# A change to a kernel

A Trainium2 kernel in raw Bass. Each change is traced through the code before it is run; then its result is given, and at the end why.

## The inputs

From the reference program:

~~~python
kernel_name = 'mk_xattn_ffn_d2_seqx_r4_003c7b'
~~~

The reference program's inputs, by name, type and shape:

~~~text
x: float32 [16, 112, 256]
ctx_512: float32 [16, 375, 128]
L0_xattn_Wq: float32 [256, 256]
L0_xattn_Wkv: float32 [512, 128]
L0_xattn_Wo: float32 [256, 256]
L0_ffn_router_w: float32 [8, 256]
L0_ffn_w1: float32 [8, 512, 256]
L0_ffn_b1: float32 [8, 512]
L0_ffn_w2: float32 [8, 256, 512]
L0_ffn_b2: float32 [8, 256]
L1_xattn_ln1_g: float32 [256]
L1_xattn_ln1_b: float32 [256]
L1_xattn_ln2_g: float32 [256]
L1_xattn_ln2_b: float32 [256]
L1_xattn_a1_wq: float32 [16, 256, 32]
L1_xattn_a1_wk: float32 [16, 256, 32]
L1_xattn_a1_wv: float32 [16, 256, 32]
L1_xattn_a1_li1_w: float32 [512, 256]
L1_xattn_a1_li1_b: float32 [256]
L1_xattn_a1_lnx_g: float32 [256]
L1_xattn_a1_lnx_b: float32 [256]
L1_xattn_a1_lny_g: float32 [256]
L1_xattn_a1_lny_b: float32 [256]
L1_xattn_a1_ln3_g: float32 [256]
L1_xattn_a1_ln3_b: float32 [256]
L1_xattn_a1_li2_w: float32 [256, 1024]
L1_xattn_a1_li2_b: float32 [1024]
L1_xattn_a1_li3_w: float32 [1024, 256]
L1_xattn_a1_li3_b: float32 [256]
L1_xattn_a2_wq: float32 [16, 256, 32]
L1_xattn_a2_wk: float32 [16, 128, 32]
L1_xattn_a2_wv: float32 [16, 128, 32]
L1_xattn_a2_li1_w: float32 [512, 256]
L1_xattn_a2_li1_b: float32 [256]
L1_xattn_a2_lnx_g: float32 [256]
L1_xattn_a2_lnx_b: float32 [256]
L1_xattn_a2_lny_g: float32 [128]
L1_xattn_a2_lny_b: float32 [128]
L1_xattn_a2_ln3_g: float32 [256]
L1_xattn_a2_ln3_b: float32 [256]
L1_xattn_a2_li2_w: float32 [256, 1024]
L1_xattn_a2_li2_b: float32 [1024]
L1_xattn_a2_li3_w: float32 [1024, 256]
L1_xattn_a2_li3_b: float32 [256]
L1_ffn_Wg: float32 [256, 8]
L1_ffn_w1: float32 [256, 1024]
L1_ffn_w2: float32 [1024, 256]
~~~

## The kernel

This version passes the check below. Parts that the changes do not touch are left out, as marked.

~~~python
from contextlib import ExitStack
import numpy as np
import concourse.bass as bass
from concourse import mybir
from concourse.alu_op_type import AluOpType as ALU
F32 = mybir.dt.float32
U32 = mybir.dt.uint32
ACT = mybir.ActivationFunctionType
AX = mybir.AxisListType
P = 128
B, S, C = 16, 112, 256
L, D = 375, 128
# ... lines 13 to 15 left out
H = 16
EPS = 1e-5
class Counter:
    def __init__(self, nc, name, per=1, step=1, items=B, follows=None):
        self.sem = follows.sem if follows else nc.alloc_semaphore(name)
        self.base = follows.base + follows.items * follows.per * follows.step if follows else 0
        self.per, self.step, self.items = per, step, items
    def __call__(self, item, k=None):
        return self.sem, self.value(item, k)
    def due(self, item, k=None):
        value = self.value(item, k)
        return not isinstance(value, int) or value > self.base
    def value(self, item, k=None):
        return item * (self.per * self.step) + (self.base + (self.per if k is None else k) * self.step)
def pipelined(eng, body, items, ahead=0, behind=0, peel=0):
    first, last = behind + 1, items - max(ahead, peel)
    if last - first < 2:
        first = last = items
    for it in range(-ahead, first):
        body(it)
    if last > first:
        with eng.Fori(first, last) as it:
            body(it)
    for it in range(last, items + behind):
        body(it)
def has(item, items=B):
# ... lines 42 to 47 stand in the diff
    def before(self, index, item):
        it = item - self.jobs[index][0]
        for back in range(1, 2 * len(self.jobs) + 1):
            wrap, at = divmod(index - back, len(self.jobs))
            distance, counter, k = self.jobs[at]
            other = it + distance if wrap == 0 else it + (wrap + distance)
            if has(other, self.items):
                return counter, other, k
        return None
def constants():
    p = np.arange(P)
    parts = dict(
        ident=np.eye(P), ones=np.ones((P, P)),
        mask0=(p[:, None] // 16 % 2 == np.arange(2)[None, :]) * (16.0 ** -0.5),
        mask1=(p[:, None] // 32 == np.arange(4)[None, :]) * (32.0 ** -0.5),
        before=(p[:, None] < p[None, :]) * 1.0,
        after=(p[:, None] > p[None, :S]) * 1.0,
        powm=np.full((P, 1), -0.5), eps=np.full((P, 1), EPS),
        iota=np.tile(np.arange(40.0), (P, 1)),
        down=np.tile(E - np.arange(float(E)), (P, 1)),
        region=np.tile(float(ROOM) * np.arange(E), (P, 1)),
        steps=np.tile(float(P) * np.arange(B * S // P), (P, 1)))
# ... lines 70 to 82 left out
FB = F1 // P
GB = 4
GROUPS = B // GB
GS = GB * S
CONST_AT, CONST = constants()
COLS = [("a1_lnx_g", 2), ("a1_lnx_b", 2), ("a1_lny_g", 2), ("a1_lny_b", 2), ("a1_ln3_g", 2), ("a1_ln3_b", 2),
        ("a1_li2_b", 8), ("a2_lnx_g", 2), ("a2_lnx_b", 2), ("a2_lny_g", 1), ("a2_lny_b", 1), ("a2_ln3_g", 2),
        ("a2_ln3_b", 2), ("a2_li2_b", 8)]
# ... lines 91 to 104 left out
def program(nc, t, out):
    te, ve, ae, ge, se = nc.tensor, nc.vector, nc.scalar, nc.gpsimd, nc.sync
    with ExitStack() as ctx:
# ... lines 108 to 123 left out
        sums = sb("sums", [S, B * H])
        rsum = sb("rsum", [S, H])
        nmax = sb("nmax", [S, H])
# ... lines 127 to 138 left out
        class Ring:
            def __init__(self, **jobs):
                assert len(jobs) % 3 == 0
                self.at = {name: n for n, name in enumerate(jobs)}
                self.turns = [Turns(B, list(jobs.values())[i::3]) for i in range(3)]
            def bank(self, name):
                return psum[:, 4 + self.at[name] % 3, :]
            def place(self, name, b):
                n = self.at[name]
                last = self.turns[n % 3].before(n // 3, b)
                if last:
                    te.wait_ge(*last[0](*last[1:]))
# ... lines 151 to 158 left out
        def pool_gate():
            ge.tensor_tensor(junk2[:, word("gpsimd")], k["eps"][0:1, :], k["eps"][0:1, :], ALU.add)
        class Norm:
            def __init__(self, tag, rows_=S, blocks=1, follows=None):
                self.rows, self.blocks = rows_, blocks
                self.buf = sb(tag + "_stat", [rows_, blocks * 10])
                b = self.buf
                self.sixes = b[:, 0:6 * blocks].rearrange("p (n s) -> p n s", n=blocks)
                self.mv = b[:, 6 * blocks:8 * blocks].rearrange("p (n s) -> p n s", n=blocks)
                self.veps, self.rstd = b[:, 8 * blocks:9 * blocks], b[:, 9 * blocks:10 * blocks]
                c = lambda name, per=1: Counter(nc, tag + "_" + name, per,
                                                follows=follows and follows.counters[name])
                self.counters = dict(bn=c("bn"), mv=c("mv"), rs=c("rs", 2), xh=c("xh"))
                self.c_bn, self.c_mv, self.c_rs, self.c_xh = self.counters.values()
# ... lines 173 to 188 left out
            def power(self, b):
                r, n = self.rows, self.blocks
                ge.wait_ge(*self.c_mv(b))
                ge.tensor_tensor(self.veps, self.mv[:, :, 1], k["eps"][0:r, :].broadcast_to([r, n]),
                                 ALU.add).then_inc(self.c_rs.sem, 1)
# ... lines 194 to 213 left out
        class Cross:
            def __init__(self, tag, dh, wq, wk, wv, by_act, ctx_step=16, follows=None):
                self.BY_ACT, self.dh, self.wq, self.wk, self.wv = by_act, dh, wq, wk, wv
                self.ways = 32 // dh
                self.chunks = n = H * dh // P
                (self.Q, self.KT, self.Vx, self.PT, self.xh, self.xT, self.OT, self.ctxT, self.cx, self.cxh,
                 self.Rs) = carve(
                    work, (P, 4, S), (P, n, L), (LK, 2000), (LK, 2, 12, S), (S, C), (P, CB, S), (P, n, S),
                    (P, L), (LK, NK, D), (LK, NK, D), (P, 512))
                self.V = self.Vx[:, 0:4 * NK * P].rearrange("p (c n m) -> p c n m", c=4, n=NK)
                (self.Pr,) = carve(wa1[:, 3072:6072], (S, 8, L))
                self.RT = self.Rs[:, 0:n * S].rearrange("p (c s) -> p c s", c=n)
                self.counters = {}
                def c(name, per=1, step=1):
                    old = follows.counters[name] if follows and name in follows.counters else None
                    self.counters[name] = Counter(nc, tag + "_" + name, per, step, follows=old)
                    return self.counters[name]
                self.c = c
                self.ctx = c("ctx", 1, ctx_step)
                self.xt, self.xtv, self.qp, self.q = c("xt"), c("xtv"), c("qp", 2), c("q", 2)
                self.kp, self.kt, self.vp, self.v = (c(x, n) for x in ("kp", "kt", "vp", "v"))
                self.s, self.mx, self.e = c("s", 8), c("mx", 8), c("e", H)
                self.tr, self.pv = c("tr", 12), c("pv", 4)
                self.ptv, self.pta = c("ptv", 12 - len(self.BY_ACT)), c("pta", len(self.BY_ACT))
                self.rcp, self.sp, self.ro, self.rv, self.on = c("rcp"), c("sp"), c("ro"), c("rv"), c("on")
# ... lines 239 to 261 left out
            def numerators(self, b, p):
# ... lines 263 to 265 left out
                for i in range(2):
                    r = 2 * (p % 2) + i
                    ae.activation(self.Pr[:, 2 * (p % 4) + i, :], psS[0:S, r, 0:L], ACT.Exp,
                                  bias=nmax[:, 2 * p + i:2 * p + i + 1],
                                  accum_out=sums[:, bass.ds(b * H + self.head(p // 2, r), 1)]).then_inc(self.e.sem, 1)
# ... lines 271 to 333 left out
            def reciprocals(self, b):
# ... lines 335 to 337 left out
                ve.reciprocal(rsum[:, :], sums[:, bass.ds(b * H, H)]).then_inc(self.rcp.sem, 1)
            def spread_reciprocals(self, b):
# ... lines 340 to 343 left out
                ge.tensor_copy(self.Rs[0:S, 0:H * self.dh].rearrange("p (h d) -> p h d", h=H),
                               rsum[:, :].unsqueeze(2).broadcast_to([S, H, self.dh])).then_inc(self.sp.sem, 1)
# ... lines 346 to 392 left out
        def add_residual0(b, bank):
            ve.wait_ge(*wo_p(b))
            ve.tensor_tensor(X[:, b, :], bank[0:S, 0:C], X[:, b, :], ALU.add).then_inc(res0.sem, 1)
# ... lines 396 to 425 left out
        def pick(b, which):
# ... lines 427 to 429 left out
            m, src = ((m_1, lg), (m_2, lg_2))[which]
            n = 5 * which
            if which == 0:
# ... lines 433 to 436 left out
            step(n + 2, ve.scalar_tensor_tensor(cand0, src, m, k["down"][0:S, :], ALU.is_equal, ALU.mult))
            step(n + 3, ve.tensor_reduce(cm0, cand0, AX.X, ALU.max))
            step(n + 4, ve.tensor_tensor(both[:, which, :], cand0, cm0.broadcast_to([S, E]), ALU.is_equal))
            if which == 0:
                step(n + 5, ve.scalar_tensor_tensor(lg_2, both[:, 0, :], -3.0e38, lg, ALU.mult, ALU.add))
            else:
                step(n + 5, ve.tensor_tensor(chosen, both[:, 0, :], both[:, 1, :], ALU.add))
# ... lines 444 to 448 left out
        def assign_slots(b, bank):
# ... lines 450 to 453 left out
            step(1, ve.tensor_tensor(pos0, bank[0:S, 0:E], next_slot, ALU.add))
            step(2, ve.tensor_tensor(next_slot, bank[0:S, E:2 * E], next_slot, ALU.add))
            step(3, ve.tensor_tensor(prod0, both, pos0.unsqueeze(1).broadcast_to([S, TOP, E]), ALU.mult))
            step(4, ve.tensor_reduce(posk0, prod0, AX.X, ALU.add))
# ... lines 458 to 484 left out
        def a0_tensor(it):
            if is_first(it + 1):
# ... lines 487 to 543 left out
        def a0_vector(it):
            for g in range(4):
# ... lines 546 to 548 left out
                if g == 0 and has(it + 1):
                    if is_first(it + 1):
                        ve.wait_ge(*s_x(0))
                    if is_first(it):
# ... lines 553 to 605 left out
        def a0_sync(it):
# ... lines 607 to 610 left out
            if is_first(it + 1):
# ... lines 612 to 617 left out
        class Chain:
            def __init__(self, tag, eng):
                self.c, self.n, self.eng = Counter(nc, tag), 0, eng
# ... lines 621 to 635 left out
        def top_two(step):
            iota8 = k["iota"][0:S, 0:E].unsqueeze(1).broadcast_to([S, B, E])
            src = LG[:, :, :]
            for m, oh in ((m1, oh1), (m2, oh2)):
                step(ve.tensor_reduce(m, src, AX.X, ALU.max))
                step(ve.tensor_tensor(eq, src, over_e(m), ALU.is_equal))
                step(ve.scalar_tensor_tensor(cand, eq, -100.0, iota8, ALU.mult, ALU.add))
                step(ve.tensor_reduce(cm, cand, AX.X, ALU.min))
                step(ve.tensor_tensor(oh, cand, over_e(cm), ALU.is_equal))
                if oh is oh1:
                    step(ve.scalar_tensor_tensor(lg2, oh1, -3.0e38, LG[:, :, :], ALU.mult, ALU.add))
                    src = lg2
        def route_vector():
# ... lines 649 to 658 left out
            step(ve.tensor_reduce(nt, over, AX.X, ALU.add))
            step(ve.tensor_tensor_scan(ntc, k["ones"][0:S, 0:E], nt, 0.0, ALU.mult, ALU.add))
            step(ve.tensor_tensor(past, k["iota"][0:1, :].unsqueeze(2).broadcast_to([1, 40, E]),
                                  ntc[0:1, :].unsqueeze(1).broadcast_to([1, 40, E]), ALU.is_ge))
            step(ve.tensor_reduce(eidf, past, AX.X, ALU.add))
            step(ve.tensor_tensor(past_nt, past, nt[0:1, :].unsqueeze(1).broadcast_to([1, 40, E]), ALU.mult))
            step(ve.tensor_reduce(done_, past_nt, AX.X, ALU.add))
            step(ve.tensor_tensor(row, k["iota"][0:1, :], done_, ALU.subtract))
            step(ve.tensor_scalar(row, row, float(P), None, ALU.mult))
            step(ve.scalar_tensor_tensor(row, eidf, float(ROOM), row, ALU.mult, ALU.add))
# ... lines 669 to 674 left out
            step(ve.scalar_tensor_tensor(gap, start, -float(P), k["region"][0:S, :], ALU.mult, ALU.add))
# ... lines 676 to 679 left out
            step(ve.tensor_reduce(off, in_gap, AX.X, ALU.add))
# ... lines 681 to 683 left out
            step(ve.tensor_scalar(p12[:, 0, :], p12[:, 1, :], 1.0, None, ALU.add))
# ... lines 685 to 695 left out
        XA, XO, hT, hid, wq2, wk2, wv2, a2_li1, a2_li2, a2_li3, f1w, f2w = carve(
            arena, (S, B, C), (S, B, C), (P, CB, B * S), (P, FB, GS), (P, CB, 512), (P, 1, 512), (P, 1, 512),
            (P, 4, C), (P, CB, F1), (P, FB, C), (P, CB, F1), (P, FB, C))
        wq1, wk1, wv1, a1_li1, a1_li2, a1_li3 = carve(
            wa1, (P, CB, 512), (P, CB, 512), (P, CB, 512), (P, 4, C), (P, CB, F1), (P, FB, C))
# ... lines 701 to 712 left out
        def m_load(j, r, it):
            at = tile_row(j)
            if isinstance(j, int) and j == 0:
# ... lines 716 to 734 left out
        def m_weights(j, r, it):
            e = expert(ve, j)
            if isinstance(j, int) and j == 0:
# ... lines 738 to 751 left out
        def m_gelu(j, r, it):
# ... lines 753 to 756 left out
            for fb in range(F0 // P):
                ins = ae.activation(hT_[:, r, fb, :], psH[:, r, fb * P:(fb + 1) * P], ACT.Gelu,
                                    bias=b1e[:, e, fb:fb + 1])
# ... lines 760 to 769 left out
        def m_bias_down(j, r, it):
# ... lines 771 to 774 left out
            ve.tensor_tensor(yg[:, r, :], psY[:, 0:C], b2e[:, e, :], ALU.add).then_inc(m_yg.sem, 1)
# ... lines 776 to 788 left out
        def moe_sync(it):
            if is_first(it):
# ... lines 791 to 827 left out
        def gather(b):
            if isinstance(b, int) and b == 0:
# ... lines 830 to 841 left out
        def combine(b):
            for n in range(TOP):
# ... lines 844 to 847 left out
                ve.scalar_tensor_tensor(X[:, b, :], yk[:, n, :], p12[:, n, bass.ds(b, 1)], X[:, b, :],
                                        ALU.mult, ALU.add).then_inc(c_cmb.sem, 1)
        HB = 512 // P
        XH = lambda cb: slice(cb * P, (cb + 1) * P)
        class Residual:
            def __init__(self, tag, norm, xb, scaled, ln, pre):
                self.norm, self.xb, self.ln, self.pre = norm, xb, ln, pre
                self.xs = scaled
                self.xa, self.fin = Counter(nc, tag + "_xa", 3), Counter(nc, tag + "_fin", 3 if pre == "a2" else 2)
            def affine(self, b):
                if is_first(b):
# ... lines 859 to 863 left out
                ge.tensor_tensor(XA[:, b, :], self.xs, rows[self.ln + "_b"], ALU.add).then_inc(self.xa.sem, 1)
                ge.wait_ge(*self.xa(b, 2))
                pool_gate()
                ge.tensor_tensor(XO[:, b, :], XA[:, b, :], rows[self.pre + "_li1_b"], ALU.add).then_inc(self.xa.sem, 1)
            def finish(self, b, norm3):
                ge.wait_ge(*norm3.c_xh(b))
                pool_gate()
                ge.tensor_tensor(XO[:, b, :], XO[:, b, :], XA[:, b, :], ALU.add).then_inc(self.fin.sem, 1)
                ge.wait_ge(*self.fin(b, 1))
                pool_gate()
                ge.tensor_tensor(XO[:, b, :], XO[:, b, :], rows[self.pre + "_li3_b"], ALU.add).then_inc(self.fin.sem, 1)
                if self.pre == "a2":
                    ge.wait_ge(*self.fin(b, 2))
                    pool_gate()
                    ge.tensor_tensor(XO[:, b, :], XO[:, b, :], X[:, b, :], ALU.add).then_inc(self.fin.sem, 1)
        def affine_copy(dst, src, g, b_, cb):
            return ae.activation(dst, src, ACT.Identity, bias=b_[:, cb:cb + 1], scale=g[:, cb:cb + 1])
# ... lines 881 to 883 left out
        nA, nB, nC, nD = Norm("nA", follows=n0), Norm("nB", follows=nr), Norm("nC"), Norm("nD")
# ... lines 885 to 901 left out
        def u_exp(b, g):
# ... lines 903 to 905 left out
            for i in range(4):
                h = 4 * g + i
                ins = ae.activation(Pr1[:, g % 2, i * S:(i + 1) * S], psS[0:S, g % 2, i * S:(i + 1) * S], ACT.Exp,
                                    bias=nmax[:, h:h + 1], accum_out=sums[:, bass.ds(b * H + h, 1)])
# ... lines 910 to 923 left out
                             k["after"][0:S, :].unsqueeze(1).broadcast_to([S, 4, S]), ALU.mult).then_inc(u_pt.sem, 1)
# ... lines 925 to 935 left out
        def u_recip(b):
# ... lines 937 to 939 left out
            ve.reciprocal(rsum[:, :], sums[:, bass.ds(b * H, H)]).then_inc(u_rcp.sem, 1)
        def u_divide(b):
# ... lines 942 to 945 left out
            ve.tensor_tensor(On1.rearrange("p (h d) -> p h d", h=H), psO[0:S, :].rearrange("p (h d) -> p h d", h=H),
                             rsum[:, :].unsqueeze(2).broadcast_to([S, H, 32]), ALU.mult).then_inc(u_on.sem, 1)
# ... lines 948 to 996 left out
        def add_out(li, res, counter):
            def action(b, bank=psM):
                ve.wait_ge(*li(b))
                ve.wait_ge(*res.xa(b))
                ve.tensor_tensor(XO[:, b, :], bank[0:S, 0:C], XO[:, b, :], ALU.add).then_inc(counter.sem, 1)
# ... lines 1002 to 1023 left out
        def bank_free1(bank, n, b):
            last = turns1[bank].before(n, b)
            if last:
                te.wait_ge(*last[0](*last[1:]))
# ... lines 1028 to 1114 left out
                if g == 3 and has(it - 1):
                    ve.wait_ge(*u_xo(it - 1))
                    nD.statistics(it - 1, XO[:, it - 1, :])
                if g == 3 and has(it + 2):
                    ve.wait_ge(*r1.xa(it + 2, 2))
                    nC.statistics(it + 2, XA[:, it + 2, :])
                if g == 3 and has(it - 1):
                    if u_ht.due(it - 2):
                        ve.wait_ge(*u_ht(it - 2))
                    nD.apply(it - 1, XO[:, it - 1, :], xh3)
        def a1_gpsimd(it):
            if has(it + 2):
                nA.power(it + 2)
            if has(it + 3):
                gather(it + 3)
            if has(it + 2):
                nB.power(it + 2)
                r1.affine(it + 2)
            if has(it - 1):
                nD.power(it - 1)
            if has(it + 2):
                nC.power(it + 2)
# ... lines 1137 to 1143 stand in the diff
                    (("h", FB, B // GB), ("gl", FB, B // GB), ("y", GB, B // GB), ("done", 1, B)), old)]
                self.h, self.gl, self.y, self.done = self.counters
            def up(self, g, f):
                if f == 0:
                    if self.ready.due(g * GB + GB - 1):
                        te.wait_ge(*self.ready(g * GB + GB - 1))
                if self.gl.due(g, f + 1 - 4):
                    te.wait_ge(*self.gl(g, f + 1 - 4))
                for cb in range(CB):
                    ins = te.matmul(psS[:, f % 4, 0:GS], self.w1[:, cb, XH(f)], hT[:, cb, bass.ds(g * GS, GS)],
                                    start=cb == 0, stop=cb == CB - 1)
                ins.then_inc(self.h.sem, 1)
            def act(self, g, f):
                ae.wait_ge(*self.h(g, f + 1))
                if f == 0:
                    if self.y.due(g - 1):
                        ae.wait_ge(*self.y(g - 1))
                if self.bias is None:
                    ins = ae.activation(hid[:, f, :], psS[:, f % 4, 0:GS], self.func)
                else:
                    ins = ae.activation(hid[:, f, :], psS[:, f % 4, 0:GS], self.func, bias=self.bias[:, f:f + 1])
                ins.then_inc(self.gl.sem, 1)
            def down(self, g, q):
                if q == 0:
                    te.wait_ge(*self.gl(g))
                if self.done.due(g * GB + q - 2):
                    te.wait_ge(*self.done(g * GB + q - 2))
                for f in range(FB):
                    ins = te.matmul(psT[0:S, q % 2, 0:C], hid[:, f, q * S:(q + 1) * S], self.w2[:, f, :],
                                    start=f == 0, stop=f == FB - 1)
                ins.then_inc(self.y.sem, 1)
            def add(self, g, q):
                ve.wait_ge(*self.y(g, q + 1))
# ... lines 1177 to 1190 stand in the diff
            return ve.tensor_tensor(XO[:, b, :], y, XO[:, b, :], ALU.add)
        f_1 = FeedForward("f1", a1_li2, k["a1_li2_b"], a1_li3, ACT.Gelu, u_htv, add_f1)
        x2 = Cross("a2", 32, wq2, wk2, wv2, [2, 5, 8, 11], ctx_step=1, follows=x0)
        nE, nF, nG = (Norm(n, follows=old) for n, old in (("nE", nA), ("nF", nB), ("nG", nC)))
        nX = Norm("nX", LK, NK, follows=nD)
        xb2, xh4, xs2 = carve(wa1, (S, C), (S, C), (S, C))
        r2 = Residual("r2", nE, xb2, xs2, "ln2", "a2")
        s_cx = Counter(nc, "cx", 1, 16)
        v_li, v_xo, v_ht, v_htv, v_ct = (Counter(nc, "a2_" + n, follows=old) for n, old in (
            ("li", u_li), ("xo", u_xo), ("ht", u_ht), ("htv", u_htv), ("ct", u_xt)))
        def transpose_rows2(b, bank):
            te.wait_ge(*nF.c_xh(b))
            transpose_blocks(x2.xh, CB, S, bank).then_inc(x2.xt.sem, 1)
        def copy_rows2(b, bank):
            ae.wait_ge(*x2.xt(b))
            for cb in range(CB):
                ins = affine_copy(x2.xT[:, cb, :], bank[:, cb * S:(cb + 1) * S], k["a2_lnx_g"], k["a2_lnx_b"], cb)
            ins.then_inc(x2.xtv.sem, 1)
        def copy_queries2(b, half, bank):
            ve.wait_ge(*x2.qp(b, half + 1))
            if x2.s.due(b - 1, 4 * (half + 1)):
                ve.wait_ge(*x2.s(b - 1, 4 * (half + 1)))
# ... lines 1213 to 1227 left out
        ring2 = Ring(t9=(-1, *x2.third(9)), q1=(0, x2.q, 2), t10=(-1, *x2.third(10)), v1=(0, x2.v, 2),
                     t11=(-1, *x2.third(11)), r=(-1, x2.rv, 1), k2=(0, x2.kt, 3), h=(-2, v_htv, 1),
# ... lines 1230 to 1237 left out
        transpose_h2, copy_h2 = transpose_h(nG, xh4, v_ht), copy_h(v_ht, "a2", v_htv)
        def rows2_statistics(b):
            if isinstance(b, int):
                ve.wait_ge(*f_1.done(b))
            nE.statistics(b, XO[:, b, :])
        def ctx_statistics(b):
            ve.wait_ge(*s_cx(b))
            nX.statistics(b, x2.cx)
        def rows2_apply(b):
            if r2.xa.due(b - 1, 1):
                ve.wait_ge(*r2.xa(b - 1, 1))
            nE.apply(b, XO[:, b, :], xb2)
        def rows2_again(b):
            ve.wait_ge(*r2.xa(b, 2))
            nF.statistics(b, XA[:, b, :])
        def queries2_apply(b):
            if x2.xt.due(b - 1):
                ve.wait_ge(*x2.xt(b - 1))
            nF.apply(b, XA[:, b, :], x2.xh)
        def ctx_apply(b):
            if v_ct.due(b - 1):
                ve.wait_ge(*v_ct(b - 1))
# ... lines 1260 to 1265 stand in the diff
                te.wait_ge(*f_1.done(B - 1))
            for g in range(4):
                bt, gt = quads_back(it, g, 1)
                bv, gv = quads_back(it, g, 2)
                if has(it):
                    x2.scores(it, 2 * g)
# ... lines 1272 to 1277 stand in the diff
                    x2.queries(it, 1, ring2.place("q1", it))
                if g == 1 and has(it):
# ... lines 1280 to 1285 stand in the diff
                    transpose_third(x2, ring2, bt, 3 * gt + 1)
                if g == 0 and has(it):
                    x2.values(it, 1, ring2.place("v1", it))
                if g == 1 and has(it):
                    x2.values(it, 3, ring2.place("v3", it))
                if g == 2 and has(it + 1):
                    transpose_rows2(it + 1, ring2.place("x", it + 1))
                if g == 3 and has(it + 1):
# ... lines 1294 to 1299 stand in the diff
                    x2.keys(it, 2, ring2.place("k2", it))
                if g == 0 and has(it - 2):
                    transpose_h2(it - 2, ring2.place("h", it - 2))
                if g == 1 and has(it):
                    x2.keys(it, 3, ring2.place("k3", it))
                if g == 1 and has(it + 1):
                    transpose_ctx(it + 1, ring2.place("ctx", it + 1))
                if g == 2 and has(it + 1):
                    x2.keys(it + 1, 0, ring2.place("k0", it + 1))
                if g == 3 and has(it + 1):
                    x2.keys(it + 1, 1, ring2.place("k1", it + 1))
# ... lines 1311 to 1326 stand in the diff
                    copy_ctx(it + 1, ring2.bank("ctx"))
                if g == 3 and has(it + 1):
                    copy_rows2(it + 1, ring2.bank("x"))
                    x2.copy_keys(it + 1, 0, ring2.bank("k0"))
                if has(it):
                    x2.numerators(it, 2 * g)
                    x2.numerators(it, 2 * g + 1)
        def a2_vector(it):
            for g in range(4):
                bt, gt = quads_back(it, g, 1)
                if g == 0 and has(it - 1):
                    x2.reciprocals(it - 1)
                if g == 2 and later(it + 1):
                    queries2_apply(it + 1)
                if has(it):
                    x2.row_max(it, 2 * g)
                    x2.row_max(it, 2 * g + 1)
                if has(bt):
                    copy_third(x2, ring2, bt, 3 * gt)
                if g == 0 and has(it):
                    copy_queries2(it, 1, ring2.bank("q1"))
                if g == 1 and has(it):
# ... lines 1349 to 1390 left out
        def a2_sync(it):
            if has(it + 1):
                if is_first(it + 1):
                    se.wait_ge(*f_1.y(0, 1))
# ... lines 1395 to 1397 left out
        def last_group(g):
            return isinstance(g, int) and g == GROUPS - 1
        def f1_tensor(g):
            for f in range(FB):
                f_1.tensor_up(g, f)
            for q in range(GB):
                if has(g, GROUPS):
                    f_1.down(g, q)
        def f1_scalar(g):
            for f in range(FB):
                f_1.scalar_act(g, f)
            f_1.scalar_ahead(g)
        def f1_vector(g):
            if last_group(g):
                rows2_statistics(0)
                ctx_statistics(0)
                rows2_apply(0)
                rows2_again(0)
                queries2_apply(0)
                ctx_apply(0)
            for q in range(GB):
                if has(g, GROUPS):
                    f_1.add(g, q)
        def f1_gpsimd(g):
            if last_group(g):
                nE.power(0)
                nX.power(0)
                r2.affine(0)
                nF.power(0)
# ... lines 1427 to 1433 stand in the diff
        def transpose_g(b):
            te.wait_ge(*nH.c_xh(b))
            if g_tv.due(b - 1):
                te.wait_ge(*g_tv(b - 1))
            transpose_blocks(xr, CB, S).then_inc(g_t.sem, 1)
        def copy_g_static(b):
            ve.wait_ge(*g_t(b))
            ve.wait_ge(*g_ta(b))
            if g_l.due(b - 1):
                ve.wait_ge(*g_l(b - 1))
            ve.tensor_copy(xTr, psum_rows(CB, S)).then_inc(g_tv.sem, 1)
        def copy_g(b):
            ae.wait_ge(*g_t(b))
            ae.activation(hT[:, :, bass.ds(b * S, S)], psum_rows(CB, S), ACT.Copy).then_inc(g_ta.sem, 1)
        def logits_g(b):
            te.wait_ge(*g_tv(b))
            if g_lv.due(b - 1):
                te.wait_ge(*g_lv(b - 1))
            for cb in range(CB):
                ins = te.matmul(psO[0:S, 0:E], xTr[:, cb, :], wg[:, cb, :], start=cb == 0, stop=cb == CB - 1)
            ins.then_inc(g_l.sem, 1)
        def copy_logits_g(b):
            ve.wait_ge(*g_l(b))
            ve.tensor_copy(LG[:, b, :], psO[0:S, 0:E]).then_inc(g_lv.sem, 1)
        def router_statistics(b):
            ve.wait_ge(*f_2.done(b))
            nH.statistics(b, X[:, b, :])
        def router_apply(b):
            if g_t.due(b - 1):
# ... lines 1463 to 1492 stand in the diff
                    if f == 2 * q + 1 and has(g - 1, GROUPS):
                        router_apply((g - 1) * GB + q)
                    if f == 2 * q + 3 and has(g - 1, GROUPS):
# ... lines 1496 to 1501 stand in the diff
                    nH.power((g - 1) * GB + q)
        gate_w = sb("gate_w", [S, B])
        c_gd, c_ge = Counter(nc, "gd"), Counter(nc, "ge")
        gchain = Chain("gating", ve)
        g_e, = carve(work[:, 8000:9000], (S, B, E))
        g_den, g_1, g_2 = carve(work[:, 9000:10000], *[(S, B)] * 3)
        def gating_vector():
            def step(ins):
                gchain(ins)
                gchain.settle()
            if g_lv.due(B - 1):
                ve.wait_ge(*g_lv(B - 1))
            top_two(step)
            ve.tensor_tensor(g_e, LG[:, :, :], over_e(m1), ALU.subtract).then_inc(c_gd.sem, 1)
            ve.wait_ge(c_ge.sem, 1)
            step(ve.tensor_reduce(g_den, g_e, AX.X, ALU.add))
            step(ve.reciprocal(g_den, g_den))
            step(ve.tensor_tensor(g_e, g_e, over_e(g_den), ALU.mult))
            for oh, dst in ((oh1, g_1), (oh2, g_2)):
                step(ve.tensor_tensor(prod, oh, g_e, ALU.mult))
                step(ve.tensor_reduce(dst, prod, AX.X, ALU.add))
            step(ve.tensor_tensor(g_den, g_1, g_2, ALU.add))
            step(ve.tensor_scalar(g_den, g_den, float(np.finfo(np.float32).eps), None, ALU.max))
            step(ve.reciprocal(g_den, g_den))
            step(ve.tensor_tensor(g_1, g_1, g_den, ALU.mult))
            step(ve.tensor_tensor(g_2, g_2, g_den, ALU.mult))
            step(ve.tensor_tensor(gate_w[:, :], g_1, g_2, ALU.add))
        def gating_scalar():
            ae.wait_ge(c_gd.sem, 1)
# ... lines 1531 to 1537 stand in the diff
                    b = g * GB + q
                    se.wait_ge(*f_3.done(b))
                    se.dma_start(out[b, :, :], X[:, b, :]).then_inc(s_out.sem, 16)
        def f3_tensor(g):
            for f in range(FB):
                f_3.tensor_up(g, f)
            for q in range(GB):
                if has(g, GROUPS):
                    f_3.down(g, q)
        def f3_scalar(g):
            for f in range(FB):
                if f == 4 and is_first(g):
                    gating_scalar()
                f_3.scalar_act(g, f)
            f_3.scalar_ahead(g)
        def f3_vector(g):
            for q in range(GB):
                if has(g, GROUPS):
                    f_3.add(g, q)
        with nc.Block() as block:
            @block.sync
            def _(eng):
                dma = lambda dst, src, c_: eng.dma_start(dst, src).then_inc(c_.sem, 16)
# ... lines 1561 to 1569 left out
                pipelined(eng, a0_sync, B, ahead=1)
# ... lines 1571 to 1580 left out
                pipelined(eng, moe_sync, TILES // R, ahead=1, behind=1)
                eng.wait_ge(*c_cmb(B - 1))
                for n, dst in (("a2_wq", wq2), ("a2_wk", wk2), ("a2_wv", wv2), ("a2_li1", a2_li1), ("a2_li2", a2_li2),
                               ("a2_li3", a2_li3), ("f1", f1w), ("f2", f2w), ("wg", wg[:, :, :])):
                    dma(dst, blocks(t[n]), s_wa2)
                pipelined(eng, a2_sync, B, ahead=1)
                pipelined(eng, f3_sync, GROUPS)
                eng.wait_ge(*s_out(0))
            @block.tensor
            def _(eng):
                eng.wait_ge(*s_const(0))
                pipelined(eng, a0_tensor, B, ahead=1, behind=2)
                eng.wait_ge(c_idx.sem, 1)
                pipelined(eng, moe_tensor, TILES // R, ahead=1, behind=1)
                eng.wait_ge(*s_wa1(0))
                pipelined(eng, a1_tensor, B, ahead=1, behind=2)
                pipelined(eng, f1_tensor, GROUPS, ahead=1, peel=1)
                pipelined(eng, a2_tensor, B, ahead=1, behind=2)
                pipelined(eng, f2_tensor, GROUPS, ahead=1, behind=1)
                pipelined(eng, f3_tensor, GROUPS, ahead=1)
            @block.scalar
            def _(eng):
                eng.wait_ge(*s_const(0))
                pipelined(eng, a0_scalar, B, ahead=1, behind=2)
                zero_tails(eng, range(1, E, 2))
                route_scalar()
                pipelined(eng, moe_scalar, TILES // R, ahead=1)
                pipelined(eng, a1_scalar, B, ahead=1, behind=2)
                pipelined(eng, f1_scalar, GROUPS, ahead=1, peel=1)
                pipelined(eng, a2_scalar, B, ahead=1, behind=2)
                pipelined(eng, f2_scalar, GROUPS, ahead=1, behind=1)
                pipelined(eng, f3_scalar, GROUPS, ahead=1)
            @block.vector
            def _(eng):
                ve.memset(zeros, 0.0).then_inc(c_zero.sem, 1)
                ve.memset(x0.V, 0.0).then_inc(c_vz.sem, 1)
                eng.wait_ge(*s_const(0))
                ve.tensor_copy(next_slot, k["region"][0:S, :]).then_inc(c_zero.sem, 1)
                ve.wait_ge(c_zero.sem, 2)
                ve.wait_ge(c_vz.sem, 1)
                pipelined(eng, a0_vector, B, ahead=1, behind=2)
                route_vector()
                pipelined(eng, moe_vector, TILES // R, ahead=1, behind=1)
                pipelined(eng, a1_vector, B, ahead=2, behind=1)
                pipelined(eng, f1_vector, GROUPS, peel=1)
                pipelined(eng, a2_vector, B, ahead=1, behind=1, peel=2)
                pipelined(eng, f2_vector, GROUPS, behind=1)
                gating_vector()
                pipelined(eng, f3_vector, GROUPS)
            @block.gpsimd
            def _(eng):
                eng.wait_ge(*s_const(0))
                pipelined(eng, a0_gpsimd, B, ahead=1, behind=2)
                pipelined(eng, a1_gpsimd, B, ahead=3, behind=1)
                pipelined(eng, f1_gpsimd, GROUPS, peel=1)
                pipelined(eng, a2_gpsimd, B, ahead=1, behind=1, peel=2)
                pipelined(eng, f2_gpsimd, GROUPS, behind=1)
def layout(i):
    a = {n: np.asarray(v) for n, v in i.items()}
    T = lambda x, *axes: np.ascontiguousarray(np.transpose(x, axes) if axes else x.T)
    g = {n[9:]: v for n, v in a.items() if n.startswith("L1_xattn_")}
    cols = np.concatenate([T(g[n].reshape(w, P)) for n, w in COLS], 1)
    heads = lambda w: T(w, 1, 0, 2).reshape(w.shape[1], H * w.shape[2])
    d = dict(x=a["x"], const=CONST, cols=cols, rows=np.stack([g[n] for n in ROWS]),
             ctx=a["ctx_512"], ctxT=T(a["ctx_512"], 0, 2, 1),
             wq0=T(a["L0_xattn_Wq"]), wkv0=T(a["L0_xattn_Wkv"]), wo0=T(a["L0_xattn_Wo"]),
             rw=T(a["L0_ffn_router_w"]), w1e=T(a["L0_ffn_w1"], 0, 2, 1), w2e=T(a["L0_ffn_w2"], 0, 2, 1),
             b1e=T(a["L0_ffn_b1"].reshape(E, F0 // P, P), 2, 0, 1), b2e=a["L0_ffn_b2"],
             wg=a["L1_ffn_Wg"], f1=a["L1_ffn_w1"], f2=a["L1_ffn_w2"])
    for p in ("a1", "a2"):
        for n in ("wq", "wk", "wv"):
            d[f"{p}_{n}"] = heads(g[f"{p}_{n}"])
# ... lines 1653 to 1667 left out
~~~

## The check

Each version is built for the chip and then run in the instruction-level simulator with its race detector on. The run must end, and the outputs must be finite and agree with the reference within bounds. A version can fail by a data race, a semaphore race, a deadlock, NaN or inf, wrong values, a read of memory that it has not written, or a refusal by the build. The simulator fills memory that was never written with NaN and refuses most reads of bytes that still belong to an earlier tile.

## Change 1, to the kernel above

~~~diff
--- before.py
+++ after.py
@@ -42,6 +42,8 @@
     return not isinstance(item, int) or 0 <= item < items
 def is_first(item):
     return isinstance(item, int) and item == 0
+def is_item(item, which):
+    return isinstance(item, int) and item == which
 class Turns:
     def __init__(self, items, jobs):
         self.items, self.jobs = items, jobs
@@ -1137,7 +1139,8 @@
             if has(it - 1):
                 r1.finish(it - 1, nD)
         class FeedForward:
-            def __init__(self, tag, w1, bias, w2, func, ready, add, follows=None):
+            def __init__(self, tag, w1, bias, w2, func, ready, add, follows=None, early=0):
+                self.early = early
                 self.w1, self.bias, self.w2, self.func, self.ready, self.post = w1, bias, w2, func, ready, add
                 old = follows.counters if follows else [None] * 4
                 self.counters = [Counter(nc, f"{tag}_{name}", per, 1, items, o) for (name, per, items), o in zip(
@@ -1177,14 +1180,14 @@
                 self.post(g * GB + q, psT[0:S, q % 2, 0:C]).then_inc(self.done.sem, 1)
             def tensor_up(self, g, f):
                 d, f = (0, f + 2) if f + 2 < FB else (1, f + 2 - FB)
-                if has(g + d, GROUPS):
+                if has(g + d, GROUPS) and not (is_first(g + d) and f < self.early):
                     self.up(g + d, f)
             def scalar_act(self, g, f):
-                if f + 2 < FB and has(g, GROUPS):
+                if f + 2 < FB and has(g, GROUPS) and not (is_first(g) and f + 2 < self.early):
                     self.act(g, f + 2)
             def scalar_ahead(self, g):
                 for f in range(2):
-                    if has(g + 1, GROUPS):
+                    if has(g + 1, GROUPS) and not (is_first(g + 1) and f < self.early):
                         self.act(g + 1, f)
         def add_f1(b, y):
             ve.wait_ge(*r1.fin(b))
@@ -1260,6 +1263,14 @@
             nX.apply(b, x2.cx, x2.cxh)
         def later(b):
             return has(b) and not is_first(b)
+        def early_up2(it, which, f):
+            if is_item(it, which):
+                if f < 4:
+                    te.wait_ge(*x2.e(B - 1, H - 3 + f))
+                f_2.up(0, f)
+        def early_act2(it, which, f):
+            if is_item(it, which):
+                f_2.act(0, f)
         def a2_tensor(it):
             if is_first(it + 1):
                 te.wait_ge(*s_wa2(0))
@@ -1272,6 +1283,10 @@
                     x2.scores(it, 2 * g + 1)
                 if has(bv):
                     x2.weigh_values(bv, gv)
+                if g == 0:
+                    early_up2(it, B, 0)
+                if g == 1:
+                    early_up2(it, B, 2)
                 if has(bt):
                     transpose_third(x2, ring2, bt, 3 * gt)
                 if g == 0 and has(it):
@@ -1280,6 +1295,9 @@
                     x2.values(it, 2, ring2.place("v2", it))
                 if g == 2 and has(it - 1):
                     li2(it - 1, ring2.place("out", it - 1))
+                if g == 2:
+                    early_up2(it, B, 3)
+                    early_up2(it, B, 4)
                 if g == 3 and has(it + 1):
                     x2.values(it + 1, 0, ring2.place("v0", it + 1))
                 if has(bt):
@@ -1294,6 +1312,8 @@
                     x2.queries(it + 1, 0, ring2.place("q0", it + 1))
                 if has(bt):
                     transpose_third(x2, ring2, bt, 3 * gt + 2)
+                if g == 0:
+                    early_up2(it, B, 1)
                 if g == 0 and has(it - 1):
                     x2.transpose_reciprocals(it - 1, ring2.place("r", it - 1))
                 if g == 0 and has(it):
@@ -1311,16 +1331,25 @@
         def a2_scalar(it):
             for g in range(4):
                 bl, gl_ = quads_back(it, g, 2)
+                if g == 1:
+                    early_act2(it, B, 0)
                 if has(bl):
                     copy_third(x2, ring2, bl, 3 * gl_ + 2)
                 if g == 0 and has(it):
                     x2.copy_keys(it, 1, ring2.bank("k1"))
                 if g == 1 and has(it - 1):
                     x2.copy_reciprocals(it - 1, ring2.bank("r"))
+                if g == 1:
+                    early_act2(it, B, 1)
                 if g == 1 and has(it):
                     x2.copy_keys(it, 2, ring2.bank("k2"))
+                if g == 1:
+                    early_act2(it, B + 1, 4)
                 if g == 1 and has(it - 2):
                     copy_h2(it - 2, ring2.bank("h"))
+                if g == 1:
+                    early_act2(it, B, 2)
+                    early_act2(it, B, 3)
                 if g == 2 and has(it):
                     x2.copy_keys(it, 3, ring2.bank("k3"))
                 if g == 2 and has(it + 1):
@@ -1427,7 +1456,7 @@
         def add_f2(b, y):
             ve.wait_ge(*r2.fin(b))
             return ve.tensor_tensor(X[:, b, :], y, XO[:, b, :], ALU.add)
-        f_2 = FeedForward("f2", a2_li2, k["a2_li2_b"], a2_li3, ACT.Gelu, v_htv, add_f2, f_1)
+        f_2 = FeedForward("f2", a2_li2, k["a2_li2_b"], a2_li3, ACT.Gelu, v_htv, add_f2, f_1, early=5)
         nH = Norm("nH", follows=nE)
         g_t, g_tv, g_ta, g_l, g_lv = (Counter(nc, "g_" + n, follows=old) for n, old in (
             ("t", rt), ("tv", rtv), ("ta", u_rcp), ("l", rl), ("lv", rlv)))
@@ -1463,30 +1492,67 @@
                 ve.wait_ge(*g_t(b - 1))
             nH.apply(b, X[:, b, :], xr)
         def f2_tensor(g):
-            for f in range(FB + GB):
-                if f >= FB and has(g, GROUPS):
-                    f_2.down(g, f - FB)
+            if is_item(g, GROUPS):
+                f_3.up(0, 0)
+                transpose_g(B - 1)
+                logits_g(B - 2)
+                f_3.up(0, 1)
+                logits_g(B - 1)
+                f_3.up(0, 2)
+                return
+            for f in range(FB):
                 for q in range(GB):
                     if f == 2 * q + 2 and has(g - 1, GROUPS):
                         transpose_g((g - 1) * GB + q)
                     if f == 2 * q + 4 and has(g - 1, GROUPS):
                         logits_g((g - 1) * GB + q)
-                if f < FB:
-                    f_2.tensor_up(g, f)
+                f_2.tensor_up(g, f)
+            last = is_item(g, GROUPS - 1)
+            for q in range(GB):
+                if has(g, GROUPS):
+                    f_2.down(g, q)
+                if q == 0 and has(g - 1, GROUPS):
+                    transpose_g(g * GB - 1)
+                    logits_g(g * GB - 2)
+                if q == 2 and has(g - 1, GROUPS):
+                    logits_g(g * GB - 1)
+                if last and q > 0:
+                    transpose_g(g * GB + q - 1)
+                if last and q > 1:
+                    logits_g(g * GB + q - 2)
         def f2_scalar(g):
+            if is_item(g, GROUPS):
+                f_3.act(0, 0)
+                copy_g(B - 1)
+                f_3.act(0, 1)
+                f_3.act(0, 2)
+                return
             for f in range(FB):
                 for q in range(GB):
                     if f == 2 * q + 2 and has(g - 1, GROUPS):
                         copy_g((g - 1) * GB + q)
                 f_2.scalar_act(g, f)
-            for q in range(GB):
-                if FB == 2 * q + 2 and has(g - 1, GROUPS):
-                    copy_g((g - 1) * GB + q)
+            if has(g - 1, GROUPS):
+                copy_g(g * GB - 1)
             f_2.scalar_ahead(g)
+            if is_item(g, GROUPS - 1):
+                for q in range(GB - 1):
+                    copy_g(g * GB + q)
         def f2_vector(g):
+            if is_item(g, GROUPS):
+                router_apply(B - 1)
+                copy_g_static(B - 2)
+                copy_logits_g(B - 3)
+                copy_g_static(B - 1)
+                copy_logits_g(B - 2)
+                copy_logits_g(B - 1)
+                return
+            last = is_item(g, GROUPS - 1)
             for f in range(FB + GB):
                 if f >= FB and has(g, GROUPS):
                     f_2.add(g, f - FB)
+                    if last:
+                        router_statistics(g * GB + f - FB)
                 for q in range(GB):
                     if f == 2 * q and has(g - 1, GROUPS):
                         router_statistics((g - 1) * GB + q)
@@ -1496,6 +1562,12 @@
                         copy_g_static((g - 1) * GB + q)
                     if f == 2 * q + 5 and has(g - 1, GROUPS):
                         copy_logits_g((g - 1) * GB + q)
+                if last and f > FB:
+                    router_apply(g * GB + f - FB - 1)
+                if last and f > FB + 1:
+                    copy_g_static(g * GB + f - FB - 2)
+                if last and f > FB + 2:
+                    copy_logits_g(g * GB + f - FB - 3)
         def f2_gpsimd(g):
             for q in range(GB):
                 if has(g - 1, GROUPS):
@@ -1531,7 +1603,7 @@
             ae.activation(g_e, g_e, ACT.Exp).then_inc(c_ge.sem, 1)
         def add_f3(b, y):
             return ve.scalar_tensor_tensor(X[:, b, :], y, gate_w[:, bass.ds(b, 1)], X[:, b, :], ALU.mult, ALU.add)
-        f_3 = FeedForward("f3", f1w, None, f2w, ACT.Relu, g_ta, add_f3, f_2)
+        f_3 = FeedForward("f3", f1w, None, f2w, ACT.Relu, g_ta, add_f3, f_2, early=3)
         def f3_sync(g):
             for q in range(GB):
                 if has(g, GROUPS):
~~~

### Trace

1. The diff, hunk by hunk.
 - `is_item` is a new helper, true only for a Python int equal to `which`.
 - `FeedForward` gains `early`. `tensor_up`, `scalar_act` and `scalar_ahead` skip group 0 for `f < early`.
 - `early_up2` and `early_act2` issue `f_2.up(0, 0..4)` and `f_2.act(0, 0..4)` from `a2_tensor` and `a2_scalar`. They touch psS banks 0 to 3, `hid`, `hT`, and the counters h and gl.
 - `f_2` gets `early=5`.
 - `f2_tensor`, `f2_scalar` and `f2_vector` get a branch for g = GROUPS. Each also gets extra work when `is_item(g, GROUPS - 1)`: the router work of group 3 moves into pass 3. This touches xr, xTr, psO, LG, and the nH and g_* counters.
 - `f_3` gets `early=3`; its ups and acts for f = 0..2 sit in pass 4.
 - No `pipelined(...)` call is in the diff.

2. Sizes. `a1_li2_b` has 8 columns, so FB = 8. B = 16, GB = 4, GROUPS = 4.

3. Is the set of early ups and acts complete?
 - For f_2, the tensor engine in a2 pass 16 issues up 0 and 1 at g=0, 2 at g=1, and 3 and 4 at g=2.
 - `tensor_up` at pass -1 maps f = 6, 7 to d = 1, f = 0, 1, both skipped. At pass 0 it skips f = 2, 3, 4 and issues 5, 6, 7. Each up occurs once and in order.
 - The acts are 0 to 3 in pass 16 and 4 in pass 17, then `scalar_act` with f + 2 >= 5. They are also complete.
 - a2_tensor and a2_scalar have ahead=1, behind=2, so first = 3 and last = 15. Passes 15, 16 and 17 are ints and `is_item` fires.

4. Do the early matmuls overwrite score banks still being read? `numerators` reads bank r = 2*(p%2)+i. Pair p=6 gives e counts 13 and 14 on banks 0 and 1; p=7 gives 15 and 16 on banks 2 and 3. `x2.e(B - 1, H - 3 + f)` waits for 13+f for bank f, which matches. For f=4, bank 0 is reused, and `self.gl.due(0, 1)` holds, so `te.wait_ge` waits for act 0.

5. Could the a2 part lock up? Scalar at pass 16, g=1 blocks on h(0,4), issued by tensor at g=2 after `li2(15)`. The third's copy, `copy_reciprocals(15)` and `copy_h2(14)` all come before acts 2 and 3 on scalar, so those inputs of tensor are already issued. The bodies of li2 and the ring2 tail are left out, so this closes only as far as the printed lines reach.

6. `hid` reuse by `f_3.act(0, 0)`: `self.y.due(-1)` gives value = base, so there is no wait. The act does wait on h(0,1), incremented by an up issued after `f_2.down(3, 3)` on the tensor queue. The Trainium skill's TensorE page states that matmuls start and complete in program order, so the reads of `hid` have ended.

7. Now the f2 phase: which passes have an int g on each engine?
 - Tensor and scalar: `pipelined(eng, f2_tensor, GROUPS, ahead=1, behind=1)`. first = 2, last = 4 - 1 = 3, last - first = 1 < 2, so first = last = 4. Passes -1..3 and then 4 are all ints. `is_item(3, 3)` is true at pass 3.
 - Vector: `pipelined(eng, f2_vector, GROUPS, behind=1)`. ahead = 0 and peel = 0, so last = 4 - 0 = 4 and first = 2. last - first = 2 is not below 2. Passes 0 and 1 are ints, `with eng.Fori(2, 4) as it` carries passes 2 and 3, and pass 4 is an int.
 - So on vector g = 3 is a loop variable. Is that variable possibly an int? `has` treats a non-int as a running loop index, and `last_group` tests isinstance while `f1_vector` is called with `peel=1` to make pass 3 static. The printed helper gives no static pass 3 for f2_vector.

8. What vector issues, by hand.
 - Pass 1: statistics for b = 0..3.
 - Pass 2 (loop): `last` is False; statistics for 4..7.
 - Pass 3 (loop, same body): `last` is False; statistics, apply, static copy and logits copy for 8..11, and adds for 12..15 at f = 8..11. The line `if last: router_statistics(...)` emits nothing.
 - Pass 4 (int): the early branch runs `router_apply(B - 1)`, `copy_g_static(B - 2)` and the rest, then `return`.
 - `router_statistics(12..15)` is never issued anywhere, nor is `router_apply(12..14)`. The old code did them in pass 4 through `has(g - 1, GROUPS)`.

9. What tensor demands in pass 3. After the f loop: down(3,0), transpose_g(11), logits_g(10). At q=1 it issues down(3,1), then `if last and q > 0: transpose_g(g * GB + q - 1)` gives transpose_g(12). That does `te.wait_ge(*nH.c_xh(12))`, which needs 13 applies above the base. Vector gives at most 12, for b = 0..11. Tensor stops there.

10. Can vector still get past this?
 - In pass 3, add(3,0) and add(3,1) find y counts 1 and 2 of group 3.
 - At f = 9, 2q+5 is 9 for q=2, the logits copy of 10, issued by tensor already.
 - At f = 10, `f_2.add(3, 2)` waits y(3, 3). down(3,2) sits behind the blocked transpose_g(12) on the tensor queue, so vector stops too.
 - Even without that, the apply of 12 is in no later vector instruction.
 - GpSimd: f2_gpsimd in pass 4 runs `nH.power(12)`, whose `ge.wait_ge(*self.c_mv(b))` has no producer.
 - Scalar stops at copy_g(12), waiting g_t(12).
 The wait cannot be met on any schedule.

11. Does anything certain come earlier? The psS traffic of step 4 is covered and passes 0 to 2 of f2 keep matching counts: the tensor order transpose(4g-1), logits(4g-2), logits(4g-1) meets vector's copies at f = 8..11. logits_g(11) at q=2 is behind the block. Nothing printed shows a prior race.

12. Weighing. The certain fault is the missing static last pass on vector: tensor takes the `last` branch at g = 3 and vector does not. The forecast is a hang, tensor waiting for the normalised row 12 and vector waiting for `y(3, 3)`. A race in unseen a2 lines is only a remote rival.

Verdict before the run: it deadlocks (chance of passing: 3 in 100).

### Result

The version deadlocked.

~~~text
DeadlockException: Deadlock detected!
simulate(): machine quiescent with 18 timeline(s) still parked — deadlock:
  core 0 I-12631: parked on SemWait { wait: SyncWait { sync_type: semaphore, id: 133, ant_name: Some("n0_mv"), wait_mode: sem_ge_imm, wait_value: Some(61), wait_reg: None }, receive_overhead_ns: 35 }
  core 0 I-13221: parked on SemWait { wait: SyncWait { sync_type: semaphore, id: 211, ant_name: Some("f1_y"), wait_mode: sem_ge_reg, wait_value: None, wait_reg: Some("DVE_tmp_11561") }, receive_overhead_ns: 11 }
  core 0 I-5517: parked on SemWait { wait: SyncWait { sync_type: semaphore, id: 135, ant_name: Some("n0_xh"), wait_mode: sem_ge_imm, wait_value: Some(61), wait_reg: None }, receive_overhead_ns: 12 }
  core 0 I-647: parked on SemWait { wait: SyncWait { sync_type: semaphore, id: 212, ant_name: Some("f1_done"), wait_mode: sem_ge_imm, wait_value: Some(33), wait_reg: None }, receive_overhead_ns: 0 }
  core 0 I-8106: parked on SemWait { wait: SyncWait { sync_type: semaphore, id: 140, ant_name: Some("a0_rt"), wait_mode: sem_ge_imm, wait_value: Some(29), wait_reg: None }, receive_overhead_ns: 8 }
[cut]
~~~

## Trying a fix

Steps 8 to 10 found it: `n0_mv` 61 and `n0_xh` 61 are row 12 (48 + 13), `a0_rt` 29 its scalar copy (16 + 13). `f2_vector` needs `peel=1`. Its unreached branch also puts statistics 13 before apply 12, and its body has logits copy 11 behind add 15.

~~~diff
--- before.py
+++ after.py
@@ -1552,4 +1552,6 @@
                 if f >= FB and has(g, GROUPS):
                     f_2.add(g, f - FB)
+                    if last and f > FB:
+                        router_apply(g * GB + f - FB - 1)
                     if last:
                         router_statistics(g * GB + f - FB)
@@ -1561,8 +1563,6 @@
                     if f == 2 * q + 3 and has(g - 1, GROUPS):
                         copy_g_static((g - 1) * GB + q)
-                    if f == 2 * q + 5 and has(g - 1, GROUPS):
+                    if f == min(2 * q + 5, FB + 2) and has(g - 1, GROUPS):
                         copy_logits_g((g - 1) * GB + q)
-                if last and f > FB:
-                    router_apply(g * GB + f - FB - 1)
                 if last and f > FB + 1:
                     copy_g_static(g * GB + f - FB - 2)
@@ -1697,5 +1697,5 @@
                 pipelined(eng, f1_vector, GROUPS, peel=1)
                 pipelined(eng, a2_vector, B, ahead=1, behind=1, peel=2)
-                pipelined(eng, f2_vector, GROUPS, behind=1)
+                pipelined(eng, f2_vector, GROUPS, behind=1, peel=1)
                 gating_vector()
                 pipelined(eng, f3_vector, GROUPS)
~~~

With `peel=1`, `last` is 3 and `first` 2, so every vector pass is an int. Each apply now reads the single `mv` before the next statistics overwrite it. Logits copy 11 moves to f = 10, so `logits_g(12)`, which waits for it ahead of `down(3, 3)`, no longer closes a cycle with `add(3, 3)`. The counts then match through row 15. The remaining risk is a race in the early `f_3` work or in left-out lines. Chance of passing: 85 in 100.

The patched version passed the check.

The run confirms the three vector edits together; none ran alone, and the patched version was not run on a chip. That each apply reads `mv` before the next statistics overwrite it rests on the left-out bodies of `statistics` and `apply`. The patch cures the hang and keeps the whole change. Passes 2 and 3 are now unrolled on vector, and in passes 1 to 3 the last logits copy of row-group g - 1 precedes `add(g, 3)`. Another place to break the cycle is tensor: `logits_g(12)` between `down(3, 3)` and `transpose_g(14)`. That variant was not run.

## Why change 1 failed

The rule that decides is from the code: a wait whose increments never come cannot be met. The Trainium skill's page on debugging hangs lists unsatisfiable waits as a cause, so a chip would hang too. Before the change the vector body needed no static pass 3: it guarded its router work with `has(g - 1, GROUPS)` and its adds with `has(g, GROUPS)`, and both hold in the loop.

The trace in hindsight. The forecast of a hang was right, by the right cause. Step 7 decided it, with steps 8 to 10, and all four hold.

The trace missed two further faults that the static last pass would meet: the cycle through `copy_logits_g(11)` and `add(3, 3)`, and `router_statistics(13)` placed before `router_apply(12)`. By the code, `peel=1` alone would still hang on the first, unless the second stopped the run sooner; no run showed it. What the second would cause rests on left-out bodies. The patched version has neither.

Step 1 says too much in that the router work of group 3 moves into pass 3: part of it, such as `router_apply(B - 1)`, stays in pass 4. Step 5 rested on left-out bodies. That tensor reached f2 pass 3 settles that the early a2 work did not hang.

To carry over. When a change adds a branch for one pass number inside a body run by `pipelined`, compute `first` and `last` for each engine whose body has such a branch and check that the pass is a Python int there. Then walk the new last pass for cycles between in-order queues.
